# A change to a kernel

A Trainium2 kernel in raw Bass. Each change is traced through the code before it is run; then its result is given, and at the end why.

## The inputs

From the reference program:

~~~python
kernel_name = 'mk_prb_d1_jaxref_r8_664e59'
_drawn_inputs = setup_inputs
def setup_inputs(seed: int=0):
    np.random.seed(seed)
    _w = jnp.asarray
    def _L0_attn_setup():
        import jax, jax.numpy as jnp
        import numpy as np
        ALPHA = 0.99
        EMBED_DIM = 128
        SEQ_LEN = 256
        BATCH = 4
        key = jax.random.key(seed)
        k1, k2, k3 = jax.random.split(key, 3)
        x = jax.random.normal(k1, (BATCH, SEQ_LEN, EMBED_DIM), dtype=jnp.float32)
        scale = 1.0 / np.sqrt(EMBED_DIM)
        W_qkv = jax.random.uniform(k2, (3 * EMBED_DIM, EMBED_DIM), dtype=jnp.float32, minval=-scale, maxval=scale)
        b_qkv = jax.random.uniform(k3, (3 * EMBED_DIM,), dtype=jnp.float32, minval=-scale, maxval=scale)
        return {'x': x, 'W_qkv': W_qkv, 'b_qkv': b_qkv}
    _L0_attn_in = _L0_attn_setup()
    def _L0_ffn_setup():
        import jax, jax.numpy as jnp
        import numpy as np
        B, K, D = (128, 32, 128)
        E = 32
        H = int(D * 0.25)
        def _rsqrt_uniform(key, shape, d):
            bound = d ** (-0.5)
            return jax.random.uniform(key, shape, jnp.float32, -bound, bound)
        key = jax.random.key(seed)
        ks = jax.random.split(key, 7)
        return {'x': jax.random.normal(ks[0], (B, K, D), jnp.float32), 'router_w': _rsqrt_uniform(ks[1], (E, D), D), 'router_b': _rsqrt_uniform(ks[2], (E,), D), 'weights1': _rsqrt_uniform(ks[3], (E, D, H), H), 'bias1': _rsqrt_uniform(ks[4], (E, H), H), 'weights2': _rsqrt_uniform(ks[5], (E, H, D), D), 'bias2': _rsqrt_uniform(ks[6], (E, D), D)}
    _L0_ffn_in = _L0_ffn_setup()
    _d = {'L0_attn_x': _L0_attn_in['x'], 'L0_attn_W_qkv': _L0_attn_in['W_qkv'], 'L0_attn_b_qkv': _L0_attn_in['b_qkv'], 'L0_ffn_router_w': _L0_ffn_in['router_w'], 'L0_ffn_router_b': _L0_ffn_in['router_b'], 'L0_ffn_weights1': _L0_ffn_in['weights1'], 'L0_ffn_bias1': _L0_ffn_in['bias1'], 'L0_ffn_weights2': _L0_ffn_in['weights2'], 'L0_ffn_bias2': _L0_ffn_in['bias2']}
    _x0 = _d['L0_attn_x']
    _d['L0_attn_x'] = jax.random.normal(jax.random.fold_in(jax.random.key(seed), 1), (8, 256, 128), dtype=_x0.dtype)
    del _x0
    return _d
def setup_inputs(seed=0):
    import zlib
    import numpy as np
    out = dict(_drawn_inputs(seed))
    spreads = {}
    factors = {'L0_ffn_bias1': 8.0, 'L0_ffn_bias2': 3.534}
    for name, (base, spread) in spreads.items():
        noise = np.random.default_rng([zlib.crc32(name.encode()), seed]).standard_normal(out[name].shape)
        drawn = base * np.exp(spread * noise) if base else spread * noise
        out[name] = jnp.asarray(drawn.astype(out[name].dtype))
    for name, factor in factors.items():
        out[name] = (out[name] * factor).astype(out[name].dtype)
    return out
~~~

## The kernel

This version passes the check below. Parts that the changes do not touch are left out, as marked.

~~~python
from contextlib import ExitStack
import numpy as np
import concourse.bass as bass
from concourse import mybir
F32 = mybir.dt.float32
F32R = mybir.dt.float32r
BF16 = mybir.dt.bfloat16
ALU = mybir.AluOpType
ACT = mybir.ActivationFunctionType
AX = mybir.AxisListType
P = 128
D = 128
SEQ = 256
BATCH = 8
TOK = BATCH * SEQ
GT = 512
NG = TOK // GT
NT = GT // P
NS = GT // SEQ
E = 32
H = 32
EB = P // H
NB = E // EB
VW = D + E + 1
ALPHA = 0.99
EPS = 1e-5
WARM = 9
QUAD = 4
RP = QUAD
RH = NB
Q = QUAD
BR = 2 * E
HT = NT // 2
W1_ENDS = (QUAD, QUAD + 2, NB)
W2_ENDS = (QUAD, NB)
OFF = float(2.0 ** 120)
LOWEST = float(np.finfo(np.float32).min)
A_ID = 0
A_Q = A_ID + P
A_BQ = A_Q + D
A_BK = A_BQ + 1
A_K = A_BK + 1
A_ROW = A_K + D
A_W = A_ROW + VW
L_ROW = A_W
L_DESC = L_ROW + VW
L_GATE = L_DESC + E
L_B2 = L_GATE + E // QUAD
L_B1 = L_B2 + D
L_UNIT = L_B1 + H
L_W = L_UNIT + NB
S_G = 0
S_W = S_G + D
S_U = S_W + 1
S_C = S_U + 1 + D
def decay_mask():
    j, i = np.arange(P)[:, None], np.arange(SEQ)[None, :]
    decay = np.float32(ALPHA) ** np.maximum(i - j, 0).astype(np.float32)
    return np.where(i >= j, decay / np.float32(np.sqrt(D)), 0).astype(np.float32)
def expert_gates():
    row, col = np.arange(P)[:, None], np.arange(E // QUAD)[None, :]
    own = (col // EB * QUAD + row // E) * EB + col % EB
    return np.where(row % E == own, OFF, -OFF).astype(np.float32)
def wait(eng, sem, value):
    if value > 0:
        eng.wait_ge(sem, value)
def build(nc, x_d, xT_d, small_d, w1_d, weights_d, later_d, out_d):
    with ExitStack() as ctx:
        def sb(name, shape, dt=F32):
            return ctx.enter_context(nc.sbuf_tensor(name, shape, dt))
        def ps(name, shape=(P, GT), dt=F32):
            return ctx.enter_context(nc.psum_tensor(name, list(shape), dt))
        def sem(name):
            return ctx.enter_context(nc.semaphore(name))
        small = sb("small", [P, L_W])
        w1_first = sb("w1_first", [P, QUAD * P])
        weights = sb("weights", [P, (NB - QUAD) * P + NB * D])
        later = sb("later", [P, SEQ + TOK - GT])
        mask = later[:, 0:SEQ]
        ident_bf = sb("ident_bf", [P, P], BF16)
        w1_hi = sb("w1_hi", [P, E * H], F32R)
        w1_lo = sb("w1_lo", [P, E * H], F32R)
        w2_hi = sb("w2_hi", [P, NB * D], F32R)
        w2_lo = sb("w2_lo", [P, NB * D], F32R)
        row_w = small[:, A_ROW:A_W]
        row_b = small[:, L_ROW:L_DESC]
        g_hi = sb("g_hi", [P, D], F32R)
        g_lo = sb("g_lo", [P, D], F32R)
        u_col = sb("u_col", [P, 1])
        lean_b = sb("lean_b", [P, 1])
        bqk = sb("bqk", [P, 1])
        ones = sb("ones", [P, P])
        minus_half = sb("minus_half", [P, NT])
        warm = sb("warm", [P, 1])
        b2_parts = sb("b2_parts", [P, D], F32R)
        b1_hi = sb("b1_hi", [P, H], F32R)
        gate = sb("gate", [P, NB // QUAD, EB, H], F32R)
        unit_hi = sb("unit_hi", [P, NB], F32R)
        unit_rest = sb("unit_rest", [P, NB, 2], F32R)
        rest_out = sb("rest_out", [P, 1])
        rest_back = sb("rest_back", [P, 1])
        x_first = sb("x_first", [P, GT])
        xT_hi = sb("xT_hi", [P, TOK], F32R)
        xT_lo = sb("xT_lo", [P, TOK], F32R)
        route = sb("route", [P, TOK], F32R)
        x_byT = sb("x_byT", [P, TOK])
        attT = sb("attT", [P, TOK])
        outT = sb("outT", [P, TOK])
        stats = sb("stats", [P, NT, 6])
        mv = sb("mv", [P, NT, 2])
        var_eps = sb("var_eps", [P, NT])
# ... lines 112 to 129 left out
        sc0_lo = sb("sc0_lo", [P, NS, SEQ], F32R)
        sc1 = sb("sc1", [P, NS, P])
        hid_hi = sb("hid_hi", [P, RH, GT], F32R)
        hid_lo = sb("hid_lo", [P, RH, GT], F32R)
        ps_hid = [ps(f"ps_hid{i}") for i in range(RP)]
        ps_y = ps("ps_y")
        ps_t = ps("ps_t")
        ps_a = ps("ps_a")
        ps_b = ps("ps_b")
        x0_in, later_in, xT_in = [sem(name) for name in ("x0_in", "later_in", "xT_in")]
        small_in, w1_in, weights_in = [sem(name) for name in ("small_in", "w1_in", "weights_in")]
        out_stored = sem("out_stored")
        ones_ready, half_set, bqk_ready, setup_mm, rowb_ready = [
            sem(name) for name in ("ones_ready", "half_set", "bqk_ready", "setup_mm", "rowb_ready")]
        warm_done = sem("warm_done")
        g_hi_ready, g_lo_ready, roww_ready, u_ready, ident_ready = [
            sem(name) for name in ("g_hi_ready", "g_lo_ready", "roww_ready", "u_ready", "ident_ready")]
        w1_hi_ready, w1_lo_ready, w2_hi_ready, w2_lo_ready = [
            sem(name) for name in ("w1_hi_ready", "w1_lo_ready", "w2_hi_ready", "w2_lo_ready")]
        b2_hi_ready, b2_ready, b1_ready, gate_ready, unit_ready, rest_mm, rest_ready = [
            sem(name) for name in ("b2_hi_ready", "b2_ready", "b1_ready", "gate_ready", "unit_ready",
                                   "rest_mm", "rest_ready")]
        stats_step, eps_ready, rstd_ready, xn_ready = [
            sem(name) for name in ("stats_step", "eps_ready", "rstd_ready", "xn_ready")]
        xT_mm, xT_ready, xT_late_ready, xT_hi_ready, xT_lo_ready = [
            sem(name) for name in ("xT_mm", "xT_ready", "xT_late_ready", "xT_hi_ready", "xT_lo_ready")]
        rows_mm, lean_ready, v_ready, v_hi_ready, v_lo_ready = [
            sem(name) for name in ("rows_mm", "lean_ready", "v_ready", "v_hi_ready", "v_lo_ready")]
        key_mm, key_ready, key_hi_ready, key_lo_ready = [
            sem(name) for name in ("key_mm", "key_ready", "key_hi_ready", "key_lo_ready")]
        argmax_step, onehot_ready, route_mm, route_ready = [
            sem(name) for name in ("argmax_step", "onehot_ready", "route_mm", "route_ready")]
        sc_mm, sc_ready, sc_hi_ready, sc_lo_ready = [
            sem(name) for name in ("sc_mm", "sc_ready", "sc_hi_ready", "sc_lo_ready")]
        att_mm, att_ready, out_ready, half_mm, half_ready = [
            sem(name) for name in ("att_mm", "att_ready", "out_ready", "half_mm", "half_ready")]
        hid_mm, hid_hi_ready, hid_lo_ready, hid_used = [
            sem(name) for name in ("hid_mm", "hid_hi_ready", "hid_lo_ready", "hid_used")]
        last = NG - 1
        def cols(t, n):
            return t[:, bass.ts(n, GT)]
        def x_tile(n, t):
            if n == 0:
                return x_first[:, t * P:(t + 1) * P]
            return later[:, SEQ + (n - 1) * GT + t * P:SEQ + (n - 1) * GT + (t + 1) * P]
        def w1_cols(w):
            if w.stop <= QUAD * P:
                return w1_first[:, w]
            return weights[:, w.start - QUAD * P:w.stop - QUAD * P]
        def w2_cols(w):
            return weights[:, (NB - QUAD) * P + w.start:(NB - QUAD) * P + w.stop]
        def half(t, h):
            return t[:, last * GT + h * GT // 2:last * GT + (h + 1) * GT // 2]
        def last_y(h):
            return (ps_y, ps_a)[h][:, 0:GT // 2]
        def first(h):
            return slice(h * GT // 2, (h + 1) * GT // 2)
        xk_first = [ps_t[:, 0:GT // 2], ps_y[:, 0:GT // 2]]
        set_up, set_up_late = ps_hid[QUAD - 1], ps_hid[QUAD - 2]
        def hid_bank(k):
            return ps_hid[k % RP][:]
        def route_bank(n):
            return ps_y if n == 0 else ps_t
        def piece_of(ends, piece):
            return slice((0, *ends)[piece] * P, ends[piece] * P)
        def pieces_for(ends, b):
            return 1 + sum(b >= end for end in ends)
        block = ctx.enter_context(nc.Block())
        @block.sync
        def _(sp):
            sp.dma_start(x_first[:], x_d).then_inc(x0_in, 16)
            sp.wait_ge(x0_in, 16)
            sp.dma_start(w1_first[:], w1_d).then_inc(w1_in, 16)
            sp.dma_start(weights[:], weights_d).then_inc(weights_in, 16)
            sp.dma_start(later[:], later_d).then_inc(later_in, 16)
            sp.dma_start(x_byT[:], xT_d).then_inc(xT_in, 16)
            for n in range(last):
                sp.wait_ge(out_ready, n + 1)
                sp.dma_start(cols(out_d, n), cols(outT, n)).then_inc(out_stored, 16)
            for h in range(2):
                sp.wait_ge(half_ready, h + 1)
                sp.dma_start(half(out_d, h), half(outT, h)).then_inc(out_stored, 16)
            sp.wait_ge(out_stored, 16 * (NG + 1))
        @block.gpsimd
        def _(pool):
            pool.memset(ones[:], 1.0).then_inc(ones_ready, 1)
            pool.memset(minus_half[:], -0.5).then_inc(half_set, 1)
            def norm_scale(n):
                wait(pool, eps_ready, n + 2)
                pool.tensor_tensor(rstd[:], var_eps[:], minus_half[:], ALU.pow).then_inc(rstd_ready, 1)
            def norm_scale_first(h):
                tiles = slice(h * HT, (h + 1) * HT)
                wait(pool, eps_ready, h + 1)
                pool.tensor_tensor(rstd[:, tiles], var_eps[:, tiles], minus_half[:, tiles],
                                   ALU.pow).then_inc(rstd_ready, 1)
            def split_values(n):
                wait(pool, v_hi_ready, n + 1)
                wait(pool, att_mm, n - 1)
                pool.tensor_tensor(v_lo[n % 2][:], v[n % 2][:, 0:NT:2, :], v_hi[n % 2][:].bitcast(F32),
                                   ALU.subtract).then_inc(v_lo_ready, 1)
            def split_keys(n):
                wait(pool, key_hi_ready, n + 1)
                wait(pool, sc_mm, n)
                pool.tensor_tensor(keyT_lo[:], keyT[:, 0:NT:2, :], keyT_hi[:].bitcast(F32),
                                   ALU.subtract).then_inc(key_lo_ready, 1)
            def split_scores(n):
                wait(pool, sc_hi_ready, n + 1)
                wait(pool, att_mm, n)
                pool.tensor_tensor(sc0_lo[:], sc0[:], sc0_hi[:].bitcast(F32),
                                   ALU.subtract).then_inc(sc_lo_ready, 1)
            def split_w1(piece):
                w = piece_of(W1_ENDS, piece)
                wait(pool, w1_hi_ready, min(piece, 1) + 1)
                pool.tensor_tensor(w1_lo[:, w], w1_cols(w), w1_hi[:, w].bitcast(F32),
                                   ALU.subtract).then_inc(w1_lo_ready, 1)
            def split_w2(piece):
                w = piece_of(W2_ENDS, piece)
                wait(pool, w2_hi_ready, piece + 1)
                pool.tensor_tensor(w2_lo[:, w], w2_cols(w), w2_hi[:, w].bitcast(F32),
                                   ALU.subtract).then_inc(w2_lo_ready, 1)
            pool.wait_ge(half_set, 1)
            norm_scale_first(0)
            norm_scale_first(1)
            split_w1(0)
            pool.wait_ge(gate_ready, 1)
            split_keys(0)
            split_w1(1)
            split_w1(2)
            norm_scale(1)
            pool.wait_ge(xn_ready, 2 * NT)
            split_w2(0)
            split_values(0)
            split_scores(0)
            split_w2(1)
            norm_scale(2)
            split_values(1)
            split_keys(1)
            for g in range(1, NG):
                split_scores(g)
                if g + 2 < NG:
                    norm_scale(g + 2)
                if g < last:
                    split_values(g + 1)
                    split_keys(g + 1)
        @block.scalar
        def _(act):
            def hidden_hi(g, b):
                k = g * NB + b
                wait(act, hid_mm, k + 1)
                wait(act, hid_used, k + 1 - RH)
                act.activation(hid_hi[:, b, :], hid_bank(k), ACT.Relu).then_inc(hid_hi_ready, 1)
            def evacuate_x(n):
                wait(act, xT_mm, n + 2)
                act.activation(xT[n % 2][:], ps_t[:], ACT.Copy).then_inc(xT_ready, 1)
                act.activation(cols(xT_hi, n), ps_t[:], ACT.Copy).then_inc(xT_hi_ready, 1)
            def value_hi(n):
                wait(act, v_ready, 2 * n + 2)
                wait(act, att_mm, n - 1)
                act.activation(v_hi[n % 2][:], v[n % 2][:, 0:NT:2, :], ACT.Copy).then_inc(v_hi_ready, 1)
            def evacuate_keys(n):
                wait(act, key_mm, n + 1)
                wait(act, sc_mm, n)
                wait(act, key_lo_ready, n)
                act.activation(keyT[:], ps_t[:], ACT.Identity, bias=u_col[:]).then_inc(key_ready, 1)
                act.activation(keyT_hi[:], ps_t[:].rearrange("p (t k) -> p t k", t=NT)[:, 0:NT:2, :],
                               ACT.Identity, bias=u_col[:]).then_inc(key_hi_ready, 1)
            def evacuate_route(n):
                wait(act, route_mm, n + 1)
                act.activation(cols(route, n), route_bank(n)[:], ACT.Copy).then_inc(route_ready, 1)
            def scores_hi(n):
                wait(act, sc_ready, n + 1)
                wait(act, att_mm, n)
                act.activation(sc0_hi[:], sc0[:], ACT.Copy).then_inc(sc_hi_ready, 1)
            act.wait_ge(ones_ready, 1)
            act.activation(warm[:], ones[:, 0:1], ACT.Relu).then_inc(warm_done, 1)
            act.wait_ge(warm_done, 1)
            act.dma_start(small[:], small_d).then_inc(small_in, 16)
            act.wait_ge(setup_mm, 1)
            act.activation(row_w[:, D + E:VW], set_up[:, S_W:S_U], ACT.Copy).then_inc(roww_ready, 1)
            act.activation(u_col[:], set_up[:, S_U:S_U + 1], ACT.Copy).then_inc(u_ready, 1)
            act.activation(g_hi[:], set_up[:, 0:D], ACT.Copy).then_inc(g_hi_ready, 1)
            act.wait_ge(xT_mm, 1)
            act.activation(xT[0][:, 0:HT, :], xk_first[0], ACT.Copy).then_inc(xT_ready, 1)
            act.activation(xT_hi[:, first(0)], xk_first[0], ACT.Copy).then_inc(xT_hi_ready, 1)
            act.wait_ge(w1_in, 16)
            w1_early, w1_rest = slice(0, W1_ENDS[0] * P), slice(W1_ENDS[0] * P, E * H)
            act.activation(w1_hi[:, w1_early], w1_cols(w1_early), ACT.Copy).then_inc(w1_hi_ready, 1)
            act.wait_ge(xT_late_ready, 1)
            act.activation(xT_hi[:, first(1)], xk_first[1], ACT.Copy).then_inc(xT_hi_ready, 1)
            act.wait_ge(setup_mm, 2)
            act.activation(lean_b[:], set_up_late[:, 0:1], ACT.Copy).then_inc(rowb_ready, 1)
            act.activation(b1_hi[:], small[:, L_B1:L_UNIT], ACT.Copy).then_inc(b1_ready, 1)
            act.activation(unit_hi[:], small[:, L_UNIT:L_W], ACT.Copy).then_inc(b1_ready, 1)
            act.activation(b2_parts[:], small[:, L_B2:L_B1], ACT.Copy).then_inc(b2_hi_ready, 1)
            act.wait_ge(weights_in, 16)
            act.activation(w1_hi[:, w1_rest], w1_cols(w1_rest), ACT.Copy).then_inc(w1_hi_ready, 1)
            act.wait_ge(u_ready, 1)
            evacuate_keys(0)
            evacuate_route(0)
            w2_early, w2_late = slice(0, W2_ENDS[0] * D), slice(W2_ENDS[0] * D, NB * D)
            act.activation(w2_hi[:, w2_early], w2_cols(w2_early), ACT.Copy).then_inc(w2_hi_ready, 1)
            for g in range(NG):
                n = g + 1
                for b in range(QUAD):
                    hidden_hi(g, b)
                if g == 0:
                    act.activation(w2_hi[:, w2_late], w2_cols(w2_late), ACT.Copy).then_inc(w2_hi_ready, 1)
                    value_hi(0)
                    act.wait_ge(rest_mm, 1)
                    act.activation(rest_out[:], ps_t[:, 0:1], ACT.Copy).then_inc(rest_ready, 1)
                    act.activation(rest_back[:], ps_t[:, 0:1], ACT.Copy, scale=-1.0).then_inc(rest_ready, 1)
                if g < last:
                    evacuate_x(n)
                scores_hi(g)
                for b in range(QUAD, NB):
                    hidden_hi(g, b)
                if g < last:
# ... lines 347 to 350 left out
        def _(dve):
            def hidden_lo(g, b):
                k = g * NB + b
                wait(dve, hid_hi_ready, k + 1)
                dve.scalar_tensor_tensor(hid_lo[:, b, :], hid_bank(k), unit_rest[:, b, 0:1].bitcast(F32),
                                         hid_hi[:, b, :].bitcast(F32), ALU.max, ALU.subtract).then_inc(hid_lo_ready, 1)
            def norm_sums(n):
                for t in range(NT):
                    part = dve.bn_stats(stats[:, t, :], x_tile(n, t))
                part.then_inc(stats_step, 1)
            def norm_moments(n):
                wait(dve, stats_step, 2 * n + 3)
                for t in range(NT):
                    part = dve.bn_aggr(mv[:, t, :], stats[:, t, :])
                part.then_inc(stats_step, 1)
                wait(dve, stats_step, 2 * n + 4)
                wait(dve, rstd_ready, n + 1)
                dve.tensor_scalar(var_eps[:], mv[:, :, 1], EPS, None, ALU.add).then_inc(eps_ready, 1)
            def norm_stats_first(h):
                tiles = range(h * HT, (h + 1) * HT)
                for t in tiles:
                    part = dve.bn_stats(stats[:, t, :], x_tile(0, t))
                part.then_inc(stats_step, 1)
                wait(dve, stats_step, 2 * h + 1)
                for t in tiles:
                    part = dve.bn_aggr(mv[:, t, :], stats[:, t, :])
                part.then_inc(stats_step, 1)
                wait(dve, stats_step, 2 * h + 2)
                dve.tensor_scalar(var_eps[:, tiles.start:tiles.stop], mv[:, tiles.start:tiles.stop, 1], EPS, None,
                                  ALU.add).then_inc(eps_ready, 1)
            def norm_apply(n, tiles=range(NT)):
                wait(dve, rstd_ready, n + 2 if tiles.start == 0 and n > 0 else tiles.stop // HT)
                wait(dve, xT_mm, n + 1 if n > 0 else 0)
                for t in tiles:
                    dve.tensor_scalar(xn[:, t, :], x_tile(n, t),
                                      mv[:, t, 0:1], rstd[:, t:t + 1], ALU.subtract,
                                      ALU.mult).then_inc(xn_ready, 1)
            def split_x(n):
                wait(dve, xT_hi_ready, n + 2)
                dve.tensor_tensor(cols(xT_lo, n), ps_t[:], cols(xT_hi, n).bitcast(F32),
                                  ALU.subtract).then_inc(xT_lo_ready, 1)
            def evacuate_leanings(n):
                wait(dve, rows_mm, 2 * n + 2)
                for k, bank in enumerate((ps_a, ps_b)):
                    dve.tensor_tensor(lean[:, 2 * k:2 * k + 2],
                                      bank[:].rearrange("p (t c) -> p t c", t=2)[:, :, D + E],
                                      lean_b[:].broadcast_to([P, 2]), ALU.add).then_inc(lean_ready, 1)
            def build_gate():
                shape = [P, E // QUAD, H]
                dve.tensor_tensor(gate[:].rearrange("p q e h -> p (q e) h"),
                                  b1_hi[:].bitcast(F32).unsqueeze(1).broadcast_to(shape),
                                  small[:, L_GATE:L_B2].unsqueeze(2).broadcast_to(shape),
                                  ALU.min).then_inc(gate_ready, 1)
            def evacuate_values(n):
                wait(dve, rows_mm, 2 * n + 2)
                wait(dve, att_mm, n - 1)
                wait(dve, v_lo_ready, n - 1)
                for k, bank in enumerate((ps_a, ps_b)):
                    dve.tensor_tensor(v[n % 2][:, 2 * k:2 * k + 2, :],
                                      bank[:].rearrange("p (t c) -> p t c", t=2)[:, :, 0:D],
                                      row_b[:, 0:D].unsqueeze(1).broadcast_to([P, 2, D]),
                                      ALU.add).then_inc(v_ready, 1)
            def top_logits(n, k):
                wait(dve, rows_mm, 2 * n + k + 1)
                for t in (2 * k, 2 * k + 1):
                    bank = (ps_a, ps_b)[k]
                    c = (t % 2) * SEQ + D
                    part = dve.tensor_tensor_reduce(logits[:, t, :], bank[:, c:c + E], row_b[:, D:D + E], 1.0,
                                                    LOWEST, ALU.add, ALU.max, top[:, t:t + 1])
                if k == 1:
                    part.then_inc(argmax_step, 1)
            def rank_top(n):
                wait(dve, argmax_step, 4 * n + 1)
                dve.tensor_tensor(is_top[:], logits[:], top[:].unsqueeze(2).broadcast_to([P, NT, E]),
                                  ALU.is_equal).then_inc(argmax_step, 1)
                wait(dve, argmax_step, 4 * n + 2)
                dve.tensor_tensor(rank[:], is_top[:],
                                  small[:, L_DESC:L_GATE].unsqueeze(1).broadcast_to([P, NT, E]),
                                  ALU.mult).then_inc(argmax_step, 1)
                wait(dve, argmax_step, 4 * n + 3)
                dve.tensor_reduce(top_rank[:], rank[:], AX.X, ALU.max).then_inc(argmax_step, 1)
                wait(dve, argmax_step, 4 * n + 4)
                wait(dve, route_mm, n)
                dve.tensor_tensor(onehot[:], rank[:].unsqueeze(2).broadcast_to([P, NT, Q, E]),
                                  top_rank[:].unsqueeze(2).unsqueeze(3).broadcast_to([P, NT, Q, E]),
                                  ALU.is_equal).then_inc(onehot_ready, 1)
            def mask_scores(n):
# ... lines 438 to 441 left out
                for s in range(NS):
                    dve.scalar_tensor_tensor(sc0[:, s, :], ps_a[:, s * SEQ:(s + 1) * SEQ],
                                             lean[:, 2 * s:2 * s + 1], mask,
                                             ALU.add, ALU.mult)
                for s in range(NS):
                    part = dve.scalar_tensor_tensor(sc1[:, s, :], ps_b[:, s * P:(s + 1) * P],
                                                    lean[:, 2 * s + 1:2 * s + 2], mask[:, 0:P],
                                                    ALU.add, ALU.mult)
                part.then_inc(sc_ready, 1)
            def add_attention(n):
                wait(dve, att_mm, n + 1)
                wait(dve, rest_ready, 2)
                dve.scalar_tensor_tensor(cols(attT, n), ps_t[:], rest_back[:], cols(x_byT, n), ALU.add,
                                         ALU.add).then_inc(att_ready, 1)
            def combine(g):
                wait(dve, att_ready, g + 1)
                wait(dve, hid_used, NB * (g + 1))
                dve.scalar_tensor_tensor(cols(outT, g), ps_y[:], rest_out[:], cols(attT, g), ALU.max,
                                         ALU.add).then_inc(out_ready, 1)
            def combine_half(h):
                if h == 0:
                    wait(dve, att_ready, NG)
                wait(dve, half_mm, h + 1)
                dve.scalar_tensor_tensor(half(outT, h), last_y(h), rest_out[:], half(attT, h), ALU.max,
                                         ALU.add).then_inc(half_ready, 1)
            def split_x_first(h):
                wait(dve, xT_hi_ready, h + 1)
                dve.tensor_tensor(xT_lo[:, first(h)], xk_first[h], xT_hi[:, first(h)].bitcast(F32),
                                  ALU.subtract).then_inc(xT_lo_ready, 1)
            dve.wait_ge(x0_in, 16)
            norm_stats_first(0)
            norm_stats_first(1)
            norm_apply(0, range(0, HT))
            dve.wait_ge(small_in, 16)
            dve.tensor_tensor(bqk[:], small[:, A_BQ:A_BK], small[:, A_BK:A_K], ALU.mult).then_inc(bqk_ready, 1)
            norm_apply(0, range(HT, NT))
            dve.tensor_copy(ident_bf[:], small[:, A_ID:A_Q]).then_inc(ident_ready, 1)
            dve.wait_ge(g_hi_ready, 1)
            dve.tensor_tensor(g_lo[:], set_up[:, 0:D], g_hi[:].bitcast(F32), ALU.subtract).then_inc(g_lo_ready, 1)
            dve.wait_ge(xT_mm, 2)
            dve.tensor_copy(xT[0][:, HT:, :], xk_first[1]).then_inc(xT_late_ready, 1)
            split_x_first(0)
            top_logits(0, 0)
            split_x_first(1)
            top_logits(0, 1)
            rank_top(0)
            dve.wait_ge(b1_ready, 2)
            build_gate()
            dve.tensor_tensor(unit_rest[:], unit_hi[:].bitcast(F32).unsqueeze(2).broadcast_to([P, NB, 2]),
                              small[:, L_UNIT:L_W].unsqueeze(2).broadcast_to([P, NB, 2]),
                              ALU.subtract).then_inc(unit_ready, 1)
            dve.wait_ge(b2_hi_ready, 1)
            low = slice(E, BR)
            dve.tensor_tensor(b2_parts[low, :], small[low, L_B2:L_B1], b2_parts[low, :].bitcast(F32),
                              ALU.subtract).then_inc(b2_ready, 1)
            dve.wait_ge(rowb_ready, 1)
            evacuate_leanings(0)
            evacuate_values(0)
            dve.wait_ge(later_in, 16)
            norm_sums(1)
            dve.wait_ge(unit_ready, 1)
            hidden_lo(0, 0)
            hidden_lo(0, 1)
# ... lines 505 to 507 left out
            norm_apply(1)
            dve.wait_ge(xT_in, 16)
            for g in range(NG):
                n = g + 1
                if g > 0:
                    for b in range(QUAD):
                        hidden_lo(g, b)
                mask_scores(g)
# ... lines 516 to 519 left out
                if g < last:
                    split_x(n)
                hidden_lo(g, QUAD)
                if g < last:
                    top_logits(n, 0)
                    top_logits(n, 1)
                hidden_lo(g, QUAD + 1)
                if g < last:
                    rank_top(n)
                add_attention(g)
                for b in range(QUAD + 2, NB):
                    hidden_lo(g, b)
                if n < last:
                    norm_moments(n + 1)
                if g < last:
                    evacuate_leanings(n)
                    evacuate_values(n)
                if n < last:
                    norm_apply(n + 1)
            combine_half(0)
            combine_half(1)
        @block.tensor
        def _(pe):
            ident = small[:, A_ID:A_Q]
            pieces = [slice(h * GT // 2, (h + 1) * GT // 2) for h in range(2)]
            def hidden(g, b):
                k = g * NB + b
                w = slice(b * P, (b + 1) * P)
                acc = hid_bank(k)
                wait(pe, hid_lo_ready, k + 1 - RP)
                if g > 0 and b == 0:
                    wait(pe, xT_lo_ready, g + 2)
                if g == 0 and b in W1_ENDS:
                    wait(pe, w1_lo_ready, pieces_for(W1_ENDS, b))
                pe.matmul(acc, w1_hi[:, w], cols(xT_hi, g), start=True, stop=False)
                pe.matmul(acc, w1_hi[:, w], cols(xT_lo, g), start=False, stop=False)
                pe.matmul(acc, w1_lo[:, w], cols(xT_hi, g), start=False, stop=False)
            def lead_hidden():
                lead = [(ps_hid[b][:], slice(b * P, (b + 1) * P)) for b in range(QUAD)]
                wait(pe, rowb_ready, 1)
                wait(pe, g_lo_ready, 1)
                for acc, w in lead:
                    pe.matmul(acc, w1_hi[:, w], cols(xT_hi, 0), start=True, stop=False)
                key_products(0)
                for acc, w in lead:
                    pe.matmul(acc, w1_hi[:, w], cols(xT_lo, 0), start=False, stop=False)
                pe.wait_ge(ident_ready, 1)
                spread_route(0)
                wait(pe, w1_lo_ready, 1)
                for acc, w in lead:
                    pe.matmul(acc, w1_lo[:, w], cols(xT_hi, 0), start=False, stop=False)
            def quad_gates(g, q):
                if g == 0 and q == 0:
                    wait(pe, gate_ready, 1)
                    wait(pe, route_ready, 1)
                for i in range(QUAD):
                    rows = slice(i * E, (i + 1) * E)
                    pe.matmul(hid_bank(g * NB + q * QUAD + i), gate[rows, q].rearrange("p e h -> p (e h)"),
                              cols(route, g)[rows], start=False, stop=True).then_inc(hid_mm, 1)
            def rest_product(q):
                if q == 0:
                    wait(pe, unit_ready, 1)
                wait(pe, w2_hi_ready, q + 1)
                for b in range(q * QUAD, (q + 1) * QUAD):
                    part = pe.matmul(ps_t[:, 0:2], w2_hi[:, b * D:(b + 1) * D], unit_rest[:, b, :],
                                     start=b == 0, stop=b == NB - 1)
                if q == 1:
                    part.then_inc(rest_mm, 1)
# ... lines 588 to 623 left out
            def transpose_x(n):
                if n == 1:
                    wait(pe, rest_ready, 2)
                wait(pe, xn_ready, NT * (n + 1))
                for t in range(NT):
                    part = pe.transpose(ps_t[:, t * P:(t + 1) * P], xn[:, t, :], ident)
                part.then_inc(xT_mm, 1)
            def transpose_first(h):
                for t in range(HT):
                    wait(pe, xn_ready, h * HT + t + 1)
                    part = pe.transpose(xk_first[h][:, t * P:(t + 1) * P], xn[:, h * HT + t, :], ident)
                part.then_inc(xT_mm, 1)
            def row_products(n):
                if n == 1:
                    wait(pe, sc_ready, 1)
                wait(pe, xT_ready, n + 1)
                for t in range(NT):
                    if n == 0 and t == HT:
                        wait(pe, xT_late_ready, 1)
                    bank = (ps_a, ps_b)[t // 2]
                    part = pe.matmul(bank[:, (t % 2) * SEQ:(t % 2) * SEQ + VW], xT[n % 2][:, t, :], row_w,
                                     start=True, stop=True)
                    if t % 2 == 1:
                        part.then_inc(rows_mm, 1)
            def spread_route(n):
                if n == 0:
                    wait(pe, onehot_ready, 1)
                wait(pe, att_ready, n)
                for t in range(NT):
                    part = pe.matmul(route_bank(n)[:, t * P:(t + 1) * P],
                                     onehot[:, t].rearrange("p q e -> p (q e)"), ident_bf[:],
                                     start=True, stop=True)
                part.then_inc(route_mm, 1)
            def key_products(n):
                if n == 0:
                    wait(pe, xT_lo_ready, 2)
                else:
                    wait(pe, route_ready, n + 1)
                pe.matmul(ps_t[:], g_hi[:], cols(xT_hi, n), start=True, stop=False)
                pe.matmul(ps_t[:], g_hi[:], cols(xT_lo, n), start=False, stop=False)
                pe.matmul(ps_t[:], g_lo[:], cols(xT_hi, n), start=False, stop=True).then_inc(key_mm, 1)
            def score_products(n):
                wait(pe, key_lo_ready, n + 1)
                wait(pe, v_ready, 2 * n + 2)
                for s in range(NS):
                    xs_hi = xT_hi[:, n * GT + s * SEQ:n * GT + (s + 1) * SEQ]
                    xs_lo = xT_lo[:, n * GT + s * SEQ:n * GT + (s + 1) * SEQ]
                    acc = ps_a[:, s * SEQ:(s + 1) * SEQ]
                    pe.matmul(acc, keyT_hi[:, s, :], xs_hi, start=True, stop=False)
                    pe.matmul(acc, keyT_hi[:, s, :], xs_lo, start=False, stop=False)
                    pe.matmul(acc, keyT_lo[:, s, :], xs_hi, start=False, stop=True)
                for s in range(NS):
                    part = pe.matmul(ps_b[:, s * P:(s + 1) * P], keyT[:, 2 * s + 1, :], xT[n % 2][:, 2 * s + 1, :],
                                     start=True, stop=True)
                part.then_inc(sc_mm, 1)
            def attention_products(n):
                if n < last:
                    wait(pe, xT_lo_ready, n + 3)
                wait(pe, sc_lo_ready, n + 1)
                for s in range(NS):
                    acc = ps_t[:, s * SEQ:(s + 1) * SEQ]
                    pe.matmul(acc, v_hi[n % 2][:, s, :], sc0_hi[:, s, :], start=True, stop=False)
                    pe.matmul(acc, v_hi[n % 2][:, s, :], sc0_lo[:, s, :], start=False, stop=False)
                    pe.matmul(acc, v_lo[n % 2][:, s, :], sc0_hi[:, s, :], start=False, stop=False)
                    part = pe.matmul(ps_t[:, s * SEQ + P:(s + 1) * SEQ], v[n % 2][:, 2 * s + 1, :], sc1[:, s, :],
                                     start=False, stop=True)
                part.then_inc(att_mm, 1)
            def keep_warm(count):
                for _ in range(count):
                    pe.matmul(ps_hid[0][:, 0:P], ones[:], ones[:], start=True, stop=True)
            pe.wait_ge(ones_ready, 1)
            keep_warm(WARM)
            pe.wait_ge(small_in, 16)
            wq, wk = small[:, A_Q:A_BQ], small[:, A_K:A_ROW]
            pe.matmul(set_up[:, S_G:S_U], wk, small[:, A_Q:A_BK], start=True, stop=True)
            pe.matmul(set_up[:, S_U:S_C], wq, small[:, A_BK:A_ROW], start=True, stop=True).then_inc(setup_mm, 1)
            transpose_first(0)
            pe.wait_ge(bqk_ready, 1)
            pe.matmul(set_up_late[:, 0:1], ones[:], bqk[:], start=True, stop=True).then_inc(setup_mm, 1)
            keep_warm(1)
            transpose_first(1)
            pe.wait_ge(roww_ready, 1)
            row_products(0)
            lead_hidden()
            quad_gates(0, 0)
            for g in range(NG):
# ... lines 710 to 743 left out
                if g < last:
# ... lines 745 to 750 left out
                    quad_gates(n, 0)
            for b in range(QUAD, NB):
                last_output(b)
def kernel(L0_attn_x, L0_attn_W_qkv, L0_attn_b_qkv, L0_ffn_router_w, L0_ffn_router_b,
           L0_ffn_weights1, L0_ffn_bias1, L0_ffn_weights2, L0_ffn_bias2):
    import concourse.bacc as bacc
    from concourse.bass_utils import run_bass_kernel_spmd
    xs, w, b = np.asarray(L0_attn_x), np.asarray(L0_attn_W_qkv), np.asarray(L0_attn_b_qkv)
    wq, wk, wv = w[0:D], w[D:2 * D], w[2 * D:]
    rows_w = np.concatenate([wv.T, np.asarray(L0_ffn_router_w).T, np.zeros((D, 1), np.float32)], axis=1)
    rows_b = np.concatenate([b[2 * D:], np.asarray(L0_ffn_router_b), np.zeros(1, np.float32)])
    b2 = np.zeros((P, D), np.float32)
    b2[0:BR] = np.concatenate([np.asarray(L0_ffn_bias2)] * 2)
    b1 = np.asarray(L0_ffn_bias1)
    ranks = np.broadcast_to((E - np.arange(E)).astype(np.float32), (P, E))
    x_rows = xs.reshape(TOK // P, P, D).transpose(1, 0, 2).reshape(P, TOK)
    w1 = np.asarray(L0_ffn_weights1).transpose(1, 0, 2).reshape(D, E * H)
    w2 = np.asarray(L0_ffn_weights2).reshape(NB, P, D).transpose(1, 0, 2).reshape(P, NB * D)
    data = {
        "in_x": x_rows[:, 0:GT],
        "in_xT": xs.reshape(TOK, D).T,
        "in_small": np.concatenate([np.eye(P, dtype=np.float32), wq, b[0:D, None], b[D:2 * D, None], wk, rows_w,
                                    np.broadcast_to(rows_b, (P, VW)), ranks, expert_gates(), b2,
                                    np.concatenate([b1] * Q), b1.reshape(NB, P).T], axis=1),
        "in_w1": w1[:, 0:QUAD * P],
        "in_weights": np.concatenate([w1[:, QUAD * P:], w2], axis=1),
        "in_later": np.concatenate([decay_mask(), x_rows[:, GT:]], axis=1),
    }
    data = {k: np.ascontiguousarray(v) for k, v in data.items()}
    nc = bacc.Bacc("TRN2", target_bir_lowering=False, num_devices=1)
    aps = [nc.dram_tensor(k, v.shape, mybir.dt.from_np(v.dtype), kind="ExternalInput").ap()
           for k, v in data.items()]
    out = nc.dram_tensor("outT_d", (P, TOK), F32, kind="ExternalOutput").ap()
    build(nc, *aps, out)
    got = run_bass_kernel_spmd(nc, [data], core_ids=[0]).results[0]["outT_d"]
    return got.T.reshape(BATCH, SEQ, D)
~~~

## The check

Each version is built for the chip and then run in the instruction-level simulator with its race detector on. The run must end, and the outputs must be finite and agree with the reference within bounds. A version can fail by a data race, a semaphore race, a deadlock, NaN or inf, wrong values, a read of memory that it has not written, or a refusal by the build. The simulator fills memory that was never written with NaN and refuses most reads of bytes that still belong to an earlier tile.

## Change 1, to the kernel above

~~~diff
--- before.py
+++ after.py
@@ -35,14 +35,14 @@
 W2_ENDS = (QUAD, NB)
 OFF = float(2.0 ** 120)
 LOWEST = float(np.finfo(np.float32).min)
-A_ID = 0
+A_ID = GT
 A_Q = A_ID + P
 A_BQ = A_Q + D
 A_BK = A_BQ + 1
 A_K = A_BK + 1
 A_ROW = A_K + D
 A_W = A_ROW + VW
-L_ROW = A_W
+L_ROW = QUAD * P
 L_DESC = L_ROW + VW
 L_GATE = L_DESC + E
 L_B2 = L_GATE + E // QUAD
@@ -64,7 +64,7 @@
 def wait(eng, sem, value):
     if value > 0:
         eng.wait_ge(sem, value)
-def build(nc, x_d, xT_d, small_d, w1_d, weights_d, later_d, out_d):
+def build(nc, first_d, second_d, weights_d, later_d, xT_d, out_d):
     with ExitStack() as ctx:
         def sb(name, shape, dt=F32):
             return ctx.enter_context(nc.sbuf_tensor(name, shape, dt))
@@ -72,8 +72,8 @@
             return ctx.enter_context(nc.psum_tensor(name, list(shape), dt))
         def sem(name):
             return ctx.enter_context(nc.semaphore(name))
-        small = sb("small", [P, L_W])
-        w1_first = sb("w1_first", [P, QUAD * P])
+        first_in = sb("first_in", [P, A_W])
+        second = sb("second", [P, L_W])
         weights = sb("weights", [P, (NB - QUAD) * P + NB * D])
         later = sb("later", [P, SEQ + TOK - GT])
         mask = later[:, 0:SEQ]
@@ -82,8 +82,8 @@
         w1_lo = sb("w1_lo", [P, E * H], F32R)
         w2_hi = sb("w2_hi", [P, NB * D], F32R)
         w2_lo = sb("w2_lo", [P, NB * D], F32R)
-        row_w = small[:, A_ROW:A_W]
-        row_b = small[:, L_ROW:L_DESC]
+        row_w = first_in[:, A_ROW:A_W]
+        row_b = second[:, L_ROW:L_DESC]
         g_hi = sb("g_hi", [P, D], F32R)
         g_lo = sb("g_lo", [P, D], F32R)
         u_col = sb("u_col", [P, 1])
@@ -99,7 +99,6 @@
         unit_rest = sb("unit_rest", [P, NB, 2], F32R)
         rest_out = sb("rest_out", [P, 1])
         rest_back = sb("rest_back", [P, 1])
-        x_first = sb("x_first", [P, GT])
         xT_hi = sb("xT_hi", [P, TOK], F32R)
         xT_lo = sb("xT_lo", [P, TOK], F32R)
         route = sb("route", [P, TOK], F32R)
@@ -136,8 +135,8 @@
         ps_t = ps("ps_t")
         ps_a = ps("ps_a")
         ps_b = ps("ps_b")
-        x0_in, later_in, xT_in = [sem(name) for name in ("x0_in", "later_in", "xT_in")]
-        small_in, w1_in, weights_in = [sem(name) for name in ("small_in", "w1_in", "weights_in")]
+        first_landed, later_in, xT_in = [sem(name) for name in ("first_landed", "later_in", "xT_in")]
+        second_landed, weights_in = [sem(name) for name in ("second_landed", "weights_in")]
         out_stored = sem("out_stored")
         ones_ready, half_set, bqk_ready, setup_mm, rowb_ready = [
             sem(name) for name in ("ones_ready", "half_set", "bqk_ready", "setup_mm", "rowb_ready")]
@@ -170,11 +169,11 @@
             return t[:, bass.ts(n, GT)]
         def x_tile(n, t):
             if n == 0:
-                return x_first[:, t * P:(t + 1) * P]
+                return first_in[:, t * P:(t + 1) * P]
             return later[:, SEQ + (n - 1) * GT + t * P:SEQ + (n - 1) * GT + (t + 1) * P]
         def w1_cols(w):
             if w.stop <= QUAD * P:
-                return w1_first[:, w]
+                return second[:, w]
             return weights[:, w.start - QUAD * P:w.stop - QUAD * P]
         def w2_cols(w):
             return weights[:, (NB - QUAD) * P + w.start:(NB - QUAD) * P + w.stop]
@@ -197,9 +196,8 @@
         block = ctx.enter_context(nc.Block())
         @block.sync
         def _(sp):
-            sp.dma_start(x_first[:], x_d).then_inc(x0_in, 16)
-            sp.wait_ge(x0_in, 16)
-            sp.dma_start(w1_first[:], w1_d).then_inc(w1_in, 16)
+            sp.dma_start(first_in[:], first_d).then_inc(first_landed, 16)
+            sp.wait_ge(first_landed, 16)
             sp.dma_start(weights[:], weights_d).then_inc(weights_in, 16)
             sp.dma_start(later[:], later_d).then_inc(later_in, 16)
             sp.dma_start(x_byT[:], xT_d).then_inc(xT_in, 16)
@@ -303,7 +301,7 @@
             act.wait_ge(ones_ready, 1)
             act.activation(warm[:], ones[:, 0:1], ACT.Relu).then_inc(warm_done, 1)
             act.wait_ge(warm_done, 1)
-            act.dma_start(small[:], small_d).then_inc(small_in, 16)
+            act.dma_start(second[:], second_d).then_inc(second_landed, 16)
             act.wait_ge(setup_mm, 1)
             act.activation(row_w[:, D + E:VW], set_up[:, S_W:S_U], ACT.Copy).then_inc(roww_ready, 1)
             act.activation(u_col[:], set_up[:, S_U:S_U + 1], ACT.Copy).then_inc(u_ready, 1)
@@ -311,16 +309,16 @@
             act.wait_ge(xT_mm, 1)
             act.activation(xT[0][:, 0:HT, :], xk_first[0], ACT.Copy).then_inc(xT_ready, 1)
             act.activation(xT_hi[:, first(0)], xk_first[0], ACT.Copy).then_inc(xT_hi_ready, 1)
-            act.wait_ge(w1_in, 16)
+            act.wait_ge(second_landed, 16)
             w1_early, w1_rest = slice(0, W1_ENDS[0] * P), slice(W1_ENDS[0] * P, E * H)
             act.activation(w1_hi[:, w1_early], w1_cols(w1_early), ACT.Copy).then_inc(w1_hi_ready, 1)
             act.wait_ge(xT_late_ready, 1)
             act.activation(xT_hi[:, first(1)], xk_first[1], ACT.Copy).then_inc(xT_hi_ready, 1)
             act.wait_ge(setup_mm, 2)
             act.activation(lean_b[:], set_up_late[:, 0:1], ACT.Copy).then_inc(rowb_ready, 1)
-            act.activation(b1_hi[:], small[:, L_B1:L_UNIT], ACT.Copy).then_inc(b1_ready, 1)
-            act.activation(unit_hi[:], small[:, L_UNIT:L_W], ACT.Copy).then_inc(b1_ready, 1)
-            act.activation(b2_parts[:], small[:, L_B2:L_B1], ACT.Copy).then_inc(b2_hi_ready, 1)
+            act.activation(b1_hi[:], second[:, L_B1:L_UNIT], ACT.Copy).then_inc(b1_ready, 1)
+            act.activation(unit_hi[:], second[:, L_UNIT:L_W], ACT.Copy).then_inc(b1_ready, 1)
+            act.activation(b2_parts[:], second[:, L_B2:L_B1], ACT.Copy).then_inc(b2_hi_ready, 1)
             act.wait_ge(weights_in, 16)
             act.activation(w1_hi[:, w1_rest], w1_cols(w1_rest), ACT.Copy).then_inc(w1_hi_ready, 1)
             act.wait_ge(u_ready, 1)
@@ -399,7 +397,7 @@
                 shape = [P, E // QUAD, H]
                 dve.tensor_tensor(gate[:].rearrange("p q e h -> p (q e) h"),
                                   b1_hi[:].bitcast(F32).unsqueeze(1).broadcast_to(shape),
-                                  small[:, L_GATE:L_B2].unsqueeze(2).broadcast_to(shape),
+                                  second[:, L_GATE:L_B2].unsqueeze(2).broadcast_to(shape),
                                   ALU.min).then_inc(gate_ready, 1)
             def evacuate_values(n):
                 wait(dve, rows_mm, 2 * n + 2)
@@ -425,7 +423,7 @@
                                   ALU.is_equal).then_inc(argmax_step, 1)
                 wait(dve, argmax_step, 4 * n + 2)
                 dve.tensor_tensor(rank[:], is_top[:],
-                                  small[:, L_DESC:L_GATE].unsqueeze(1).broadcast_to([P, NT, E]),
+                                  second[:, L_DESC:L_GATE].unsqueeze(1).broadcast_to([P, NT, E]),
                                   ALU.mult).then_inc(argmax_step, 1)
                 wait(dve, argmax_step, 4 * n + 3)
                 dve.tensor_reduce(top_rank[:], rank[:], AX.X, ALU.max).then_inc(argmax_step, 1)
@@ -468,19 +466,19 @@
                 wait(dve, xT_hi_ready, h + 1)
                 dve.tensor_tensor(xT_lo[:, first(h)], xk_first[h], xT_hi[:, first(h)].bitcast(F32),
                                   ALU.subtract).then_inc(xT_lo_ready, 1)
-            dve.wait_ge(x0_in, 16)
+            dve.wait_ge(first_landed, 16)
             norm_stats_first(0)
             norm_stats_first(1)
             norm_apply(0, range(0, HT))
-            dve.wait_ge(small_in, 16)
-            dve.tensor_tensor(bqk[:], small[:, A_BQ:A_BK], small[:, A_BK:A_K], ALU.mult).then_inc(bqk_ready, 1)
+            dve.tensor_tensor(bqk[:], first_in[:, A_BQ:A_BK], first_in[:, A_BK:A_K], ALU.mult).then_inc(bqk_ready, 1)
             norm_apply(0, range(HT, NT))
-            dve.tensor_copy(ident_bf[:], small[:, A_ID:A_Q]).then_inc(ident_ready, 1)
+            dve.tensor_copy(ident_bf[:], first_in[:, A_ID:A_Q]).then_inc(ident_ready, 1)
             dve.wait_ge(g_hi_ready, 1)
             dve.tensor_tensor(g_lo[:], set_up[:, 0:D], g_hi[:].bitcast(F32), ALU.subtract).then_inc(g_lo_ready, 1)
             dve.wait_ge(xT_mm, 2)
             dve.tensor_copy(xT[0][:, HT:, :], xk_first[1]).then_inc(xT_late_ready, 1)
             split_x_first(0)
+            dve.wait_ge(second_landed, 16)
             top_logits(0, 0)
             split_x_first(1)
             top_logits(0, 1)
@@ -488,11 +486,11 @@
             dve.wait_ge(b1_ready, 2)
             build_gate()
             dve.tensor_tensor(unit_rest[:], unit_hi[:].bitcast(F32).unsqueeze(2).broadcast_to([P, NB, 2]),
-                              small[:, L_UNIT:L_W].unsqueeze(2).broadcast_to([P, NB, 2]),
+                              second[:, L_UNIT:L_W].unsqueeze(2).broadcast_to([P, NB, 2]),
                               ALU.subtract).then_inc(unit_ready, 1)
             dve.wait_ge(b2_hi_ready, 1)
             low = slice(E, BR)
-            dve.tensor_tensor(b2_parts[low, :], small[low, L_B2:L_B1], b2_parts[low, :].bitcast(F32),
+            dve.tensor_tensor(b2_parts[low, :], second[low, L_B2:L_B1], b2_parts[low, :].bitcast(F32),
                               ALU.subtract).then_inc(b2_ready, 1)
             dve.wait_ge(rowb_ready, 1)
             evacuate_leanings(0)
@@ -540,7 +538,7 @@
             combine_half(1)
         @block.tensor
         def _(pe):
-            ident = small[:, A_ID:A_Q]
+            ident = first_in[:, A_ID:A_Q]
             pieces = [slice(h * GT // 2, (h + 1) * GT // 2) for h in range(2)]
             def hidden(g, b):
                 k = g * NB + b
@@ -693,10 +691,10 @@
                     pe.matmul(ps_hid[0][:, 0:P], ones[:], ones[:], start=True, stop=True)
             pe.wait_ge(ones_ready, 1)
             keep_warm(WARM)
-            pe.wait_ge(small_in, 16)
-            wq, wk = small[:, A_Q:A_BQ], small[:, A_K:A_ROW]
-            pe.matmul(set_up[:, S_G:S_U], wk, small[:, A_Q:A_BK], start=True, stop=True)
-            pe.matmul(set_up[:, S_U:S_C], wq, small[:, A_BK:A_ROW], start=True, stop=True).then_inc(setup_mm, 1)
+            pe.wait_ge(first_landed, 16)
+            wq, wk = first_in[:, A_Q:A_BQ], first_in[:, A_K:A_ROW]
+            pe.matmul(set_up[:, S_G:S_U], wk, first_in[:, A_Q:A_BK], start=True, stop=True)
+            pe.matmul(set_up[:, S_U:S_C], wq, first_in[:, A_BK:A_ROW], start=True, stop=True).then_inc(setup_mm, 1)
             transpose_first(0)
             pe.wait_ge(bqk_ready, 1)
             pe.matmul(set_up_late[:, 0:1], ones[:], bqk[:], start=True, stop=True).then_inc(setup_mm, 1)
@@ -767,14 +765,13 @@
     w1 = np.asarray(L0_ffn_weights1).transpose(1, 0, 2).reshape(D, E * H)
     w2 = np.asarray(L0_ffn_weights2).reshape(NB, P, D).transpose(1, 0, 2).reshape(P, NB * D)
     data = {
-        "in_x": x_rows[:, 0:GT],
-        "in_xT": xs.reshape(TOK, D).T,
-        "in_small": np.concatenate([np.eye(P, dtype=np.float32), wq, b[0:D, None], b[D:2 * D, None], wk, rows_w,
-                                    np.broadcast_to(rows_b, (P, VW)), ranks, expert_gates(), b2,
-                                    np.concatenate([b1] * Q), b1.reshape(NB, P).T], axis=1),
-        "in_w1": w1[:, 0:QUAD * P],
+        "in_first": np.concatenate([x_rows[:, 0:GT], np.eye(P, dtype=np.float32), wq, b[0:D, None],
+                                    b[D:2 * D, None], wk, rows_w], axis=1),
+        "in_second": np.concatenate([w1[:, 0:QUAD * P], np.broadcast_to(rows_b, (P, VW)), ranks, expert_gates(),
+                                     b2, np.concatenate([b1] * Q), b1.reshape(NB, P).T], axis=1),
         "in_weights": np.concatenate([w1[:, QUAD * P:], w2], axis=1),
         "in_later": np.concatenate([decay_mask(), x_rows[:, GT:]], axis=1),
+        "in_xT": xs.reshape(TOK, D).T,
     }
     data = {k: np.ascontiguousarray(v) for k, v in data.items()}
     nc = bacc.Bacc("TRN2", target_bir_lowering=False, num_devices=1)
~~~

### Trace

1. Hunks in order.
 - Constants: `A_ID = GT`, `L_ROW = QUAD * P`; all A_ and L_ offsets move.
 - `build` signature: new names and order of the DRAM arguments.
 - Buffers `small`, `w1_first`, `x_first` go; `first_in` [128, A_W] and `second` [128, L_W] come.
 - `row_w` aliases `first_in`, `row_b` aliases `second`.
 - Semaphores `x0_in`, `small_in`, `w1_in` go; `first_landed`, `second_landed` come.
 - `x_tile` and `w1_cols` read the new buffers.
 - SP: one load of `first_in`, a wait, then weights, later, xT. ACT: load of `second`.
 - ACT: wait on `second_landed` before `w1_hi`; b1, unit and b2 copies read `second`.
 - DVE: gate, rank, unit_rest and b2_parts read `second`; bqk and ident_bf read `first_in`; the wait on `small_in` goes, and a wait on `second_landed` is added before `top_logits(0, 0)`.
 - PE: `ident`, `wq`, `wk` and the setup operands come from `first_in` after `first_landed`.
 - Host: `data` regrouped and reordered.

2. Offsets against host layout. A_ID=512, A_Q=640, A_BQ=768, A_BK=769, A_K=770, A_ROW=898, A_W=898+161=1059. `in_first` concatenates 512 (x), 128 (eye), 128 (wq), 1, 1, 128 (wk), 161 (rows_w) = 1059, in that order. Each name hits its piece. L_ROW=512, L_DESC=673, L_GATE=705, L_B2=713, L_B1=841, L_UNIT=873, L_W=881. `in_second` is 512 (w1), 161, 32, 8, 128, 32, 8 = 881, in that order. Both match.

3. Argument order. `aps` follows the dict: first, second, weights, later, xT. The signature reads `first_d, second_d, weights_d, later_d, xT_d, out_d`. Shapes agree: xT is [128, 2048] into `x_byT`, and later is 256+1536=1792 into `SEQ + TOK - GT`=1792. No swap.

4. Setup matmuls. The first reads 640:769, width 129, into `S_G:S_U` = 0:129. The second reads 769:898, width 129, into `S_U:S_C` = 129:258. The contents are wq with bq, and bk with wk, as before. `wk`=first_in[:, 770:898] is 128 columns. Operands stay fp32 in SBUF, outputs stay within one bank. Legal.

5. Does every PE read of `first_in` follow its DMA? `pe.wait_ge(first_landed, 16)` stands before the setup matmuls, the transposes with `ident`, and `row_products`. The full increment of 16 means the data has landed. `row_w` also needs its last column, written by ACT; `pe.wait_ge(roww_ready, 1)` precedes `row_products(0)`.

6. ACT writes `row_w[:, D + E:VW]`, column 1058 of `first_in`. Can this race the DMA into `first_in`? ACT has waited `setup_mm` 1, incremented by a PE matmul that follows PE's wait on `first_landed`, so the DMA is finished. Earlier readers of column 1058: setup matmuls stop at 897, DVE's bqk at 769, ident_bf at 639, x tiles at 511. None overlaps, so merging x into the same tensor makes no shared bytes.

7. DVE start. `dve.wait_ge(first_landed, 16)` precedes `norm_stats_first(0)`, whose `x_tile(0, t)` reads 0:512. The removed `small_in` wait had guarded bqk (768:770), ident_bf (512:640), and later reads of row_b, ranks, gates, units, b2. The first two now lie in `first_in`, already waited for. The rest lie in `second`: their first DVE reader is `top_logits(0, 0)` through `row_b[:, D:D + E]`, columns 640:672, and `dve.wait_ge(second_landed, 16)` stands directly before it. `split_x_first(0)` ahead of that wait reads only `xk_first[0]` and `xT_hi`. `rank_top`, `build_gate`, `unit_rest`, `b2_parts` and `evacuate_values` all come later on DVE.

8. DVE neighbours after the moved wait: bqk now follows `norm_apply(0, range(0, HT))` with no wait between. Its inputs are DMA bytes and its output is `bqk`, while norm_apply writes `xn`. There is no read-after-write between them. The new wait lies between `split_x_first(0)` (writes `xT_lo`) and `top_logits` (reads ps_a), again unrelated.

9. ACT reads of `second`. `act.wait_ge(second_landed, 16)` precedes the `w1_hi` early copy, with `w1_cols(slice(0, 512))` giving `second[:, 0:512]`. The b1, unit and b2 copies follow it. Formerly they relied on `setup_mm` for `small`; the new order is direct. ACT's rest copy, 512:1024, has stop above 512 and reads `weights` after `weights_in`.

10. Pool. `split_w1(0)` reads `second[:, 0:512]`. Pool waits `w1_hi_ready` 1, which ACT increments after waiting `second_landed`, so the DMA is ordered through that chain. Pieces 1 (512:768) and 2 (768:1024) read `weights` after `w1_hi_ready` 2, behind `weights_in`. Pool reads nothing of `first_in`.

11. Semaphore race? `first_landed` and `second_landed` each have one DMA adding 16, and every wait is for 16. `weights_in`, `later_in`, `xT_in` likewise stay one DMA each. No mixed increments.

12. Could the new waits deadlock? The DMA of `second` is issued by ACT after `warm_done`, which needs only `ones_ready` from Pool. ACT then waits `setup_mm` (PE, from `first_landed`), `xT_mm` 1 (PE, from DVE's xn), then `second_landed`. DVE reaches its wait after g_lo, xT_mm 2, the late copy and xT_hi_ready 1, which ACT gives before its own wait. PE's second transposes need bqk and xn, both given by DVE before its wait. The DMA depends on none of them, so no cycle forms.

13. Removed names. Printed uses of `small`, `x_first`, `w1_first`, `x0_in`, `small_in`, `w1_in` were searched in each block: x_tile, w1_cols, row aliases, build_gate, rank_top, bqk, ident_bf, unit_rest, b2_parts, the ACT copies, PE setup and `ident`. All are renamed. `first_in` does not shadow the helper `first(h)`. The omitted lines, with parts of `last_output`, `mask_scores` and `output`, are not guessed at.

14. Space: old 916+512+512=1940 columns, new 1059+881=1940. No growth beyond possible padding. Partition starts: `second[low]` and `b2_parts[low]` both start at 32, the same quadrant; the other two-input DVE operations start at 0. Element alignment is 4 bytes everywhere. The DMAs have 128 rows of 4236 and 3524 bytes, far below the 65,535 descriptors per engine that the Trainium skill's page "DMA: Bandwidth & Descriptors" sets.

15. Weighing. No step yields a fault. The riskiest new access is DVE's read of `row_b` in `second` by `top_logits(0, 0)`, closed by `dve.wait_ge(second_landed, 16)`. Second is ACT's write into `first_in` column 1058, closed by `act.wait_ge(setup_mm, 1)` behind PE's `first_landed` wait. The arithmetic is unchanged, so values should stay the same. The forecast is that the version will pass.

Verdict before the run: it passes the check (chance of passing: 96 in 100).

### Result

The version passed the check. It also gave the right result on a Trainium2 chip.

## Why change 1 passed

A near version failed with a data race:

~~~text
RaceCondition: Single-core race (core 0)
READ(second) without proper synchronization with prior op WRITE(second) that updates w1_in to 16, but this READ only waited on w1_in >= 0. The prior op is SDMA packets on HWDGE queue of Activation (qActDynamicHW) engines 0,1,2,3,4,5,6,7,8,9,10,11,12,13,14,15 (#0 on engine 0).
Prior Instruction I-132 : ACT DMACopy wait:S[warm_done]>=1 out=[dt.float32@second_set:[[881, 128], [1, 881]]] in=[dt.float32@in_second_set:[[881, 128], [1, 881]]] queue=qActDynamicHW mode=Copy oob_is_err=True cce_op=AluOpType.bypass single_packet=False ant_dge_precooked=True  update:S[w1_in]+=16
[cut]
~~~

From that version to this one (the hunks that bear on the fault; 4 others are left out):

~~~diff
--- before.py
+++ after.py
@@ -302,5 +302,5 @@
             act.activation(warm[:], ones[:, 0:1], ACT.Relu).then_inc(warm_done, 1)
             act.wait_ge(warm_done, 1)
-            act.dma_start(second[:], second_d).then_inc(w1_in, 16)
+            act.dma_start(second[:], second_d).then_inc(second_landed, 16)
             act.wait_ge(setup_mm, 1)
             act.activation(row_w[:, D + E:VW], set_up[:, S_W:S_U], ACT.Copy).then_inc(roww_ready, 1)
@@ -467,9 +467,8 @@
                 dve.tensor_tensor(xT_lo[:, first(h)], xk_first[h], xT_hi[:, first(h)].bitcast(F32),
                                   ALU.subtract).then_inc(xT_lo_ready, 1)
-            dve.wait_ge(x0_in, 16)
+            dve.wait_ge(first_landed, 16)
             norm_stats_first(0)
             norm_stats_first(1)
             norm_apply(0, range(0, HT))
-            dve.wait_ge(x0_in, 16)
             dve.tensor_tensor(bqk[:], first_in[:, A_BQ:A_BK], first_in[:, A_BK:A_K], ALU.mult).then_inc(bqk_ready, 1)
             norm_apply(0, range(HT, NT))
@@ -480,4 +479,5 @@
             dve.tensor_copy(xT[0][:, HT:, :], xk_first[1]).then_inc(xT_late_ready, 1)
             split_x_first(0)
+            dve.wait_ge(second_landed, 16)
             top_logits(0, 0)
             split_x_first(1)
~~~

The version holds because every read of the two merged buffers is ordered after the DMA that fills the buffer: PE, DVE and ACT wait on that DMA's semaphore or behind an engine that did, and Pool reads `second` only after `w1_hi_ready`, which ACT raises after its own wait on `second_landed`. The weakest place is DVE's first read of `second`. Before the change, `dve.wait_ge(small_in, 16)` covered both the early columns and `row_b`. Now `row_b = second[:, L_ROW:L_DESC]` arrives in another load, issued by ACT. `dve.wait_ge(second_landed, 16)`, directly before `top_logits(0, 0)`, restores the order for that read and for the later DVE reads of ranks, gates, units and b2.

The near version lacked that line. It had a second `dve.wait_ge(x0_in, 16)` before the bqk product, which orders only `first_in`. Its message reports a `READ(second)` against the ACT DMA I-132 that updates `w1_in` to 16, with the reader having "only waited on w1_in >= 0". The reading instruction is cut off; it is likely DVE's `top_logits(0, 0)` reading `row_b[:, D:D + E]`, since ACT waited for `w1_in` itself and Pool follows ACT through `w1_hi_ready`. The renaming of semaphores changes nothing by itself.

The rule comes from the message: a read has to be ordered after the DMA that writes its bytes, here by a wait that reaches the writing DMA's increment or by a wait on an engine that has already waited for it. The DMA skill page agrees that only the full 16 means that all data landed.

The trace in hindsight. The forecast was right. Step 7 decided it: it lists which readers lost `small_in`, places them in `first_in` or `second`, and closes the latter with `dve.wait_ge(second_landed, 16)` before `top_logits(0, 0)`. Step 15 names that same read as the riskiest, and the near version's race is on the same buffer. Recounted: A_W is 1059, L_W is 881 (the message prints 881 too), old and new totals are both 1940 columns, rows are 4236 and 3524 bytes. Steps 6, 9, 10 and 12 hold against the code. The pass settles, for the simulator, the doubt about the left-out lines raised in step 13; the chip run gave the right result.

To carry over. When input loads are regrouped into other buffers, list for each engine every read that the old wait covered, and check that a wait for the new buffer's own DMA, or a wait on an engine that has already waited for it, comes before that engine's first read of it. Here a repeated wait on the other load's semaphore, `x0_in`, orders nothing for the load of `second`.
